# A change to a kernel

A Trainium2 kernel in raw Bass. Each change is traced through the code before it is run; then its result is given, and at the end why.

## The inputs

From the reference program:

~~~python
kernel_name = 'mk_perceiver_d2_seqx_r4_6875f8'
~~~

The reference program's inputs, by name, type and shape:

~~~text
x: float32 [2, 256, 256]
ctx_1024: float32 [2, 4096, 256]
L0_xattn_Wq: float32 [256, 512]
L0_xattn_Wk: float32 [256, 512]
L0_xattn_Wv: float32 [256, 512]
L0_xattn_Wo: float32 [512, 256]
L0_xattn_bo: float32 [256]
L0_attn_wq: float32 [256, 256]
L0_attn_wk: float32 [256, 256]
L0_attn_wv: float32 [256, 256]
L0_attn_wgq: float32 [256, 128]
L0_attn_wgk: float32 [256, 128]
L0_attn_wgv: float32 [256, 128]
L0_attn_r_out_w: float32 [128, 256]
L0_attn_gate_local_w: float32 [16, 16]
L0_attn_gate_remote_w: float32 [16, 16]
L0_attn_w_out: float32 [256, 256]
L0_ffn_gate_w: float32 [256, 8]
L0_ffn_w1: float32 [8, 256, 1024]
L0_ffn_b1: float32 [8, 1024]
L0_ffn_w2: float32 [8, 1024, 256]
L0_ffn_b2: float32 [8, 256]
L1_xattn_wq: float32 [256, 256]
L1_xattn_bq: float32 [256]
L1_xattn_wk: float32 [256, 256]
L1_xattn_bk: float32 [256]
L1_xattn_wv: float32 [256, 256]
L1_xattn_bv: float32 [256]
L1_xattn_wo: float32 [256, 256]
L1_xattn_bo: float32 [256]
L1_attn_w: float32 [256]
L1_attn_u: float32 [256]
L1_attn_mix_k: float32 [256]
L1_attn_mix_v: float32 [256]
L1_attn_mix_r: float32 [256]
L1_attn_Wk: float32 [256, 256]
L1_attn_Wv: float32 [256, 256]
L1_attn_Wr: float32 [256, 256]
L1_attn_Wo: float32 [256, 256]
L1_ffn_Wr: float32 [8, 256]
L1_ffn_W1: float32 [8, 256, 1024]
L1_ffn_W2: float32 [8, 1024, 256]
~~~

## The kernel

This version passes the check below. Parts that the changes do not touch are left out, as marked.

~~~python
import numpy as np
import concourse.bass as bass
from concourse import mybir
from contextlib import ExitStack
F32 = mybir.dt.float32
BF16 = mybir.dt.bfloat16
F32R = mybir.dt.float32r
U32 = mybir.dt.uint32
ALU = mybir.AluOpType
ACT = mybir.ActivationFunctionType
AX = mybir.AxisListType
B, S, D = 2, 256, 256
# ... lines 13 to 15 left out
CHUNK = 512
NCH = CTX // CHUNK
KT = CHUNK // 128
# ... lines 19 to 22 left out
UNITS = 4
CHUNKS = UNITS * NCH
LAG = NCH + 1
STEPS = CHUNKS + LAG
HPU0, HPU1 = 4, 8
TURNED = CHUNKS // 2
VRING = 10
ERING = LAG + 1
# ... lines 31 to 36 left out
def is_turned(g):
    return 0 <= g < CHUNKS and g // NCH % 2 == 0
def turned_up_to(g):
    return sum(is_turned(n) for n in range(g + 1))
def perceiver(nc, ins, out):
    ctx = ExitStack()
    with ctx:
# ... lines 44 to 63 left out
        def at(name, start, shape, dt=F32):
            return nc.alloc_sbuf_tensor_at(name, [128, *shape], dt, offset=base + 4 * start)
        arena = at("arena", 0, [20480])[:]
        q_hi, q_hh, q_lm = (at(f"q_{part}", 20480 + 4096 * n, [16, S], F32R) for n, part in enumerate(("hi", "hh", "lm")))
        c_hi, c_lo = (at(f"c_{part}", 32768 + 1024 * n, [2, CHUNK], F32R) for n, part in enumerate(("hi", "lo")))
        w_split = at("w_split", 34816, [4, 1024], F32R)
        wk_hi, wk_lo, wv_hi, wv_lo = (w_split[:, n, :].rearrange("p (f n) -> p f n", f=2) for n in range(4))
# ... lines 71 to 75 left out
        k0 = at("k0", 0, [LAG, HPU0, CHUNK], F32R)
        v0 = at("v0", 18432, [LAG, KT, 256])
        w0 = at("w0", 27648, [HPU0, CHUNK], F32R)
# ... lines 79 to 84 stand in the diff
        raw0 = at("raw0", 15360, [3, 2, 512])
        oT0 = qT
        wout0 = at("wout0", 34816, [4, D])
        c1 = [(at("c_hi1", 38912, [2, CHUNK], F32R), at("c_lo1", 43008, [2, CHUNK], F32R)), (c_hi, c_lo)]
        ef1 = at("ef1", 0, [ERING, 2, CHUNK], F32R)
        v1 = at("v1", 10240, [VRING, KT, 16, 17])
        st1 = at("st1", 21120, [4, CHUNK], F32R)
# ... lines 92 to 104 left out
        split_ctx = nc.dram_tensor("split_ctx", (B, NCH, 2, 128, 2 * CHUNK), F32).ap()
        bank = [ctx.enter_context(nc.psum_tensor(f"bank{i}", [128, 512], F32)) for i in (0, 1)]
        score = [ctx.enter_context(nc.psum_tensor(f"score{i}", [128, 1024], F32)) for i in range(2)]
# ... lines 108 to 115 left out
        set0 = phase("set0", "wk wv wq w0 whl qp q wo op res bias")
# ... lines 117 to 122 left out
            def n(self, key, count):
                return count + self.base[key]
# ... lines 125 to 133 left out
        CROSS = "ctx tr ch cl cw cr0 cr1 kp kh kl vp v ms red m mt mr md qh qs ql s p av st0 st1 st2 st3 acc accd d dc rd o ob"
        total0 = dict(ctx=16 * TURNED, tr=2 * TURNED, ch=2 * TURNED, cl=2 * TURNED, cw=32 * TURNED, cr0=16 * TURNED, cr1=16 * TURNED, kp=2 * CHUNKS, kh=2 * CHUNKS, kl=2 * CHUNKS,
                      vp=2 * CHUNKS, v=2 * CHUNKS, ms=8 * CHUNKS, red=8 * CHUNKS, m=UNITS, mt=UNITS, mr=UNITS, md=16 * UNITS,
# ... lines 137 to 139 left out
        a0 = Phase(cross_sems, {k: 0 for k in total0})
        a1 = Phase(cross_sems, total0)
        ln_counts = dict(var=1, std=1, xn=TT, tr=1, xT=2)
        ln_sems = {k: sem(f"ln_{k}") for k in ln_counts}
        LN = [Phase(ln_sems, {k: n * total for k, total in ln_counts.items()}) for n in range(6)]
# ... lines 145 to 151 stand in the diff
        def query_bank1(j):
            return score[0][:, 0:S] if j == 0 else mix[:, 0:S]
        def query_bank(j):
            return score[1][:, 512 * j:512 * j + S] if j < 2 else mix[:, 0:S]
        def values1(u, i):
# ... lines 157 to 162 stand in the diff
            if t // NCH % 2 == 0:
                return [(), (0, 1), (), (2, 3, 4, 5), (), (), (), ()], (4, 6), 3
            return [(), (0, 1), (), (2, 3), (4, 5), (), (), ()], (5, 7), 4
        def done0(t, use):
            kind, n = use[0], int(use[1:] or 0)
            if kind == "d":
                return ("dc", (t - LAG) // NCH) if t > LAG and (t - LAG) % NCH == 0 else None
            if kind == "m":
                return ("red", 8 * (t - 1) + n + 1) if LAG <= t <= CHUNKS else None
            if kind == "t":
                return ("cl", 2 * half_index(t + 1) + n + 1) if is_turned(t + 1) else None
            return ({"k": "kl", "v": "v"}[kind], 2 * t + n + 1) if 0 <= t < CHUNKS else None
        def done1(t, use):
            kind, n = use[0], int(use[1:])
            if kind == "m":
                return ("red", 16 * (t - 1) + n + 1) if LAG <= t <= CHUNKS else None
            if not 0 <= t < CHUNKS:
                return None
            if kind == "v":
# ... lines 182 to 191 stand in the diff
        def bank_of(a, t, use):
            return ring[place_of(a, t, use)]
        def freed(a, t, use):
            place, done = place_of(a, t, use), done0 if a is a0 else done1
            earlier = uses_of(a, t)[:uses_of(a, t).index(use)]
# ... lines 197 to 255 left out
        cm = once("cm", dict(a0="sp", a1="sp", b0="sp", b1="sp", h="pe", g="act", y="pe", yc="dve"), "lp t ex c xh xl pa pw pm pmc tr trc s res iota wr")
# ... lines 257 to 288 left out
        rw_y, rw_x = (at(f"rw_{k}", 3072 * n, [3, 2, B, S]) for n, k in enumerate("yx"))
        rw_k, rw_v, rw_uk, rw_sr, rw_no, rw_A, rw_A2, rw_B2, rw_num, rw_den, rw_out = (
            at(f"rw_{k}", 6144 + 1024 * n, [2, B, S]) for n, k in enumerate("k v uk sr no A A2 B2 num den out".split()))
        rw_o, rw_p, rw_q = (at(f"rw_{k}", 17408 + 1032 * n, [2, B, S + 1]) for n, k in enumerate("o p q".split()))
# ... lines 293 to 306 left out
        before = P[:, 3, 0:128]
        @program.sync
        def _(sp):
# ... lines 310 to 313 left out
            def cross0():
                a = a0
# ... lines 316 to 318 left out
                        sp.wait_ge(a["tr"], a.n("tr", 2 * half_index(g)))
                    sp.dma_start(c_in[:], chunks[half_index(g)]).then_inc(a["ctx"], 16)
                def store_split(g):
# ... lines 322 to 334 stand in the diff
                        sp.wait_ge(a["kl"], a.n("kl", 2 * g + 2))
                    if g:
                        sp.wait_ge(a["s"], a.n("s", 4 * (g - 1) + h + 1))
                    sp.dma_start(w0[0:64, h, :].bitcast(F32), k0[rows, g % LAG, h, :].bitcast(F32)).then_inc(a[f"st{h}"], 16)
                context(0)
                for n, w in ((1, "Wk"), (0, "Wq"), (2, "Wv")):
                    sp.dma_start(raw0[:, n, :, :], ins[f"L0_xattn_{w}"].rearrange("(f p) n -> p f n", p=128)).then_inc(set0[w.lower()], 16)
                sp.dma_start(row[0:1, 0:D], ins["L0_xattn_bo"].rearrange("(a n) -> a n", a=1)).then_inc(set0["bias"], 16)
                context(1)
# ... lines 344 to 349 stand in the diff
                    if is_turned(t + 2):
# ... lines 351 to 357 stand in the diff
                        sp.dma_start(wout0[:], ins["L0_xattn_Wo"].rearrange("(k p) n -> p k n", p=128)).then_inc(set0["wo"], 16)
                        attention_weights()
            def load_split1(g):
                a, (u, i) = a1, divmod(g, NCH)
                if g >= 2:
                    before_u, before_i = divmod(g - 2, NCH)
                    if before_u % 2 == 0:
                        sp.wait_ge(a["vp"], a.n("vp", values1(before_u, before_i) + 2))
                    else:
                        sp.wait_ge(a["kp"], a.n("kp", g - 1))
                for part in range(2):
                    sp.dma_start(c1[g % 2][part][:].rearrange("p f n -> p (f n)").bitcast(F32), split_ctx[u // 2, i, part]).then_inc(a[f"cr{g % 2}"], 16)
            def weights1():
                for n, w in enumerate(("w", "u", "mix_k", "mix_v", "mix_r")):
                    for f in range(2):
                        sp.dma_start(rw_vec[:, n, f:f + 1], ins[f"L1_attn_{w}"][128 * f:128 * f + 128].rearrange("(p a) -> p a", a=1)).then_inc(rw["w"], 16)
                for n, w in enumerate(("wq", "wk", "wv")):
                    sp.dma_start(nat1[:, n, :, :], ins[f"L1_xattn_{w}"].rearrange("(o p) n -> p o n", p=128)).then_inc(set1["w"], 16)
                sp.dma_start(wo_nat[:], ins["L1_xattn_wo"].rearrange("(o p) n -> p o n", p=128)).then_inc(set1["w"], 16)
                sp.wait_ge(a0["cw"], a0.n("cw", 32 * TURNED))
                load_split1(0)
                sp.dma_start(row[0:1, 0:D], ins["L1_xattn_bo"].rearrange("(a n) -> a n", a=1)).then_inc(set1["bias"], 16)
                for n, w in enumerate(("bq", "bk")):
# ... lines 381 to 389 left out
            def cross1():
                stage_free(3)
                for g in range(1, CHUNKS):
                    load_split1(g)
                    if g == LAG:
                        sp.wait_ge(set1["wop"], 2)
                        for n, w in enumerate(("Wk", "Wv", "Wr", "Wo")):
                            sp.dma_start(rw_nat[:, n], ins[f"L1_attn_{w}"].rearrange("(o p) n -> p o n", p=128)).then_inc(rw["w"], 16)
            def attention_weights():
                for n, w in enumerate(("wq", "wk", "wv")):
                    sp.dma_start(la_wqkv[:, n], ins[f"L0_attn_{w}"].rearrange("(f p) n -> p f n", p=128)).then_inc(la["w"], 16)
                for n, w in enumerate(("wgq", "wgk", "wgv")):
# ... lines 402 to 407 left out
                for n, w in enumerate(("gate_local_w", "gate_remote_w")):
# ... lines 409 to 459 left out
        def _(pool):
# ... lines 461 to 514 left out
            def cross1():
# ... lines 516 to 518 left out
                pool.memset(v1[:, :, :, :, 16:17], 1.0).then_inc(set1["ones"], 1)
                pool.wait_ge(set1["ones"], 1)
                def queries(u):
                    if u >= 2:
                        pool.wait_ge(a["s"], a.n("s", 8 * NCH * (u - 1)))
                    for k in range(4):
                        pool.wait_ge(a["qh"], a.n("qh", 8 * u + 2 * k + 2))
                        for block in (0, 2):
                            if u or k or block:
                                pool.wait_ge(a["qs"], a.n("qs", 8 * u + 2 * k + block // 2))
                            pool.tensor_copy(qs1[32 * block:32 * block + 32, u % 2, 2 * k:2 * k + 2, :],
                                             masked_queries1(u)[32 * k:32 * k + 32, 2 * k:2 * k + 2, :].bitcast(F32)).then_inc(a["qs"], 1)
                    pool.wait_ge(a["qs"], a.n("qs", 8 * u + 8))
                def stage_keys(g, k):
# ... lines 533 to 537 left out
                    for block, part in ((0, 0), (1, 0), (2, 1)):
                        pool.tensor_copy(st1[32 * block:32 * block + 32, k, :], ef1[rows, g % ERING, part, :].bitcast(F32)).then_inc(a[f"st{k}"], 16)
# ... lines 540 to 548 left out
                queries(0)
                high_queries(1)
                for g in range(CHUNKS):
                    if g % NCH == 2 and g // NCH + 1 < UNITS:
                        queries(g // NCH + 1)
# ... lines 554 to 618 left out
        def _(act):
# ... lines 620 to 628 left out
            def turned(n):
                ln = LN[n]
                act.wait_ge(ln["tr"], ln.n("tr", 1))
                act.activation(xnT[:, 0, :], bank[0][:], ACT.Copy).then_inc(ln["xT"], 1)
            def layer_norm(n):
                deviation(n)
                turned(n)
            def context_high(g, f):
                a = a0
# ... lines 638 to 644 stand in the diff
                for f in range(2):
                    context_high(0, f)
                act.wait_ge(set0["wk"], 16)
                act.activation(wk_hi, raw0[:, 1, :, :], ACT.Copy).then_inc(set0["w0"], 1)
                turned(0)
                act.wait_ge(set0["wv"], 16)
                act.activation(wv_hi, raw0[:, 2, :, :], ACT.Copy).then_inc(set0["w0"], 1)
            def cross0():
                a = a0
                def weights_of(u):
                    return unit_of(u)[1]
                def scaled_queries(j):
                    b, n = divmod(j, 4)
                    act.wait_ge(set0["qp"], j + 1)
                    act.activation(qT[:, n, S * b:S * b + S], query_bank(j), ACT.Copy, scale=64 ** -0.5).then_inc(set0["q"], 1)
                def queries(u, h):
                    b, half = unit_of(u)
                    rows = slice(64 * (h % 2), 64 * (h % 2) + 64)
                    act.wait_ge(set0["q"], min(2 * u + 2, 8))
                    if u == 3 and h == 0:
                        act.wait_ge(a["s"], a.n("s", 4 * NCH))
                    for dst in (slice(0, 64), slice(64, 128)):
                        act.activation(qh0[dst, u % 3, h, :], qT[rows, 2 * half + h // 2, S * b:S * b + S], ACT.Copy).then_inc(a["qh"], 1)
# ... lines 668 to 676 left out
                def keys(g, n):
                    src = bank_of(a, g, f"k{n}")
                    act.wait_ge(a["kp"], a.n("kp", 2 * g + n + 1))
                    act.activation(k0[0:64, g % LAG, 2 * n, :], src[0:64], ACT.Copy)
                    act.activation(k0[64:128, g % LAG, 2 * n + 1, :], src[64:128], ACT.Copy).then_inc(a["kh"], 1)
                def values(g, n):
                    act.wait_ge(a["vp"], a.n("vp", 2 * g + n + 1))
                    act.activation(v0[:, g % LAG, 2 * n:2 * n + 2, :].rearrange("p k d -> p (k d)"), bank_of(a, g, f"v{n}")[:],
                                   ACT.Copy).then_inc(a["v"], 1)
                def shift_row(u):
                    if u:
                        act.wait_ge(a["md"], a.n("md", 16 * u))
                    act.wait_ge(a["mt"], a.n("mt", u + 1))
                    act.activation(shift[0:8, :], score[1][0:8, 0:128], ACT.Copy).then_inc(a["mr"], 1)
                    act.wait_ge(a["mr"], a.n("mr", u + 1))
                    act.dma_start(ql0[64:65, u % 2, :, :].rearrange("a h q -> a (h q)").bitcast(F32), shift[0:8, :].bitcast(F32)).then_inc(a["md"], 16)
                def mixed(u):
                    b, half = unit_of(u)
                    act.wait_ge(a["av"], a.n("av", 2 * NCH * (u + 1)))
                    act.activation(oT0[:, 2 * half:2 * half + 2, S * b:S * b + S], mix[:].rearrange("p (n q) -> p n q", n=2),
                                   ACT.Copy).then_inc(a["ob"], 1)
                def sums(u):
                    act.wait_ge(a["d"], a.n("d", u + 1))
                    if u:
                        act.wait_ge(a["o"], a.n("o", u))
# ... lines 702 to 713 stand in the diff
                        for h in range(HPU0):
                            weights(g, h)
                    if t < CHUNKS:
                        for n in range(2):
                            keys(t, n)
                    if 1 <= t <= 6:
                        scaled_queries(t + 1)
                    if t % NCH == 0 and 0 < t <= CHUNKS:
# ... lines 722 to 733 stand in the diff
                act.activation(shift[0:1, 0:1], ones[0:1, 0:1], ACT.Sqrt)
                for n in range(3):
                    act.wait_ge(set1["wT"], n + 1)
                    pt = score[n // 2][:, 512 * (n % 2):512 * (n % 2) + 512]
                    if n == 2:
                        act.activation(wqT1[:], pt.rearrange("p (f n) -> p f n", f=2), ACT.Copy).then_inc(set1["wTc"], 1)
                    else:
                        hi = (wk_hi, wv_hi)[n]
                        act.activation(hi[:, :, 0:256], pt.rearrange("p (f n) -> p f n", f=2), ACT.Copy).then_inc(set1["w0"], 1)
            def cross1():
# ... lines 744 to 751 left out
                def keys(g):
                    half = unit_of(g // NCH)[1]
                    act.wait_ge(a["kp"], a.n("kp", g + 1))
                    act.activation(ef1[:, g % ERING, 0, :], bank_of(a, g, "k0")[:], ACT.Identity, bias=bias[:, 2 + half:3 + half]).then_inc(a["kh"], 1)
                def values(u, i, n):
                    count = values1(u, i) + n + 1
                    act.wait_ge(a["vp"], a.n("vp", count))
                    act.activation(v1[:, (NCH * (u // 2) + i) % VRING, 2 * n:2 * n + 2, :, 0:16],
                                   bank_of(a, NCH * u + i, f"v{n}")[:].rearrange("p (k h d) -> p k h d", k=2, h=16), ACT.Copy).then_inc(a["v"], 1)
                def shift_row(u):
                    if u:
                        act.wait_ge(a["md"], a.n("md", 16 * u))
                    act.wait_ge(a["mt"], a.n("mt", u + 1))
                    act.activation(shift[0:16, :], score[1][0:16, 0:128], ACT.Copy).then_inc(a["mr"], 1)
                    act.wait_ge(a["mr"], a.n("mr", u + 1))
                    act.dma_start(qs1[96:97, u % 2, :, :].rearrange("a h q -> a (h q)").bitcast(F32), shift[0:16, :].bitcast(F32)).then_inc(a["md"], 16)
                def mixed(u):
                    b, half = unit_of(u)
                    act.wait_ge(a["av"], a.n("av", 8 * NCH * (u + 1)))
                    act.activation(oT1[:, 2 * half:2 * half + 2, S * b:S * b + S], mix[:].rearrange("p (n q) -> p n q", n=2),
                                   ACT.Copy).then_inc(a["ob"], 1)
                def sums(u):
# ... lines 774 to 776 left out
                    act.activation(den1[:], score[1][:, 0:512].rearrange("p (n q) -> p n q", n=2), ACT.Copy).then_inc(a["dc"], 1)
                for t in range(STEPS):
                    g = t - LAG
                    u, i = divmod(t, NCH)
                    if g < 0:
                        keys(t)
                        if u % 2 == 0:
                            values(u, i, 0)
                            values(u, i, 1)
                        if t in (4, 5):
                            act.wait_ge(set1["wop"], t - 3)
                            act.activation(wout1[:, 2 * (t - 4):2 * (t - 4) + 2, :], mix[:].rearrange("p (k n) -> p k n", k=2), ACT.Copy).then_inc(set1["wTc"], 1)
                        if t == NCH:
                            shift_row(0)
# ... lines 791 to 796 left out
                    for n in range(8):
                        weights(g, n)
                        if t < CHUNKS:
                            if n == slots_of(t)[2] and (i or u % 2 == 0):
                                keys(t)
                            if i and n in (5, 7) and u % 2 == 0:
                                values(u, i, n // 2 - 2)
                    if i == 0:
                        if t <= CHUNKS:
                            shift_row(u - 1)
# ... lines 807 to 810 left out
                        if t < CHUNKS and u % 2 == 0:
                            values(u, i, 0)
                            values(u, i, 1)
            def local_attention():
                act.wait_ge(la["pd"], 1)
                for f in range(2):
                    act.wait_ge(la["pj"], 2 * f + 1)
                    act.activation(la_QT[:, f, :], score[f][:, 0:TOK], ACT.Copy).then_inc(la["pa"], 1)
                    act.wait_ge(la["pj"], 2 * f + 2)
                    act.activation(la_KT[:, f, WIN:], score[f][:, TOK:2 * TOK], ACT.Copy).then_inc(la["pa"], 1)
                    act.wait_ge(la["pa"], 3 * f + 1)
                    act.activation(la_Qm[:, 4 * f, :, 0, :], la_QT[:, f, :].rearrange("p (n q) -> p n q", q=WIN), ACT.Copy, scale=la_maskq[:, 0:1]).then_inc(la["pa"], 1)
                act.wait_ge(la["pj"], 5)
                act.activation(la_GQT[:], bank[2][:], ACT.Copy).then_inc(la["pa"], 1)
                act.wait_ge(la["gp"], 1)
                act.activation(la_gate[:], bank[3][:, 384:512].rearrange("p (n w a) -> p n w a", w=2, a=PAIRS), ACT.Sigmoid).then_inc(la["ga"], 1)
                for n in range(2):
                    act.wait_ge(la["pv"], 3 + n)
                    act.activation(la_V[:, 4 + 2 * n:6 + 2 * n, :, 0:HD], bank[2 + n][:].rearrange("p (w h d) -> p w h d", w=2, d=HD), ACT.Copy).then_inc(la["pa"], 1)
                def exponentials(n):
# ... lines 831 to 834 left out
                    for k in range(PAIRS):
                        part = la_S[:, n % 3, 128 * k:128 * k + 128]
                        last = act.activation(part, part, ACT.Exp, bias=la_m[:, n % 3, k:k + 1])
                    last.then_inc(la["e"], 1)
                def turned_context(n):
# ... lines 840 to 843 left out
                    act.activation(la_cT[:, blk // 2 % 2, :, WIN * (blk % 2):WIN * (blk % 2) + WIN],
                                   bank[1][:, 128 * (blk % 2):128 * (blk % 2) + 128].rearrange("p (r q) -> p r q", r=2), ACT.Copy).then_inc(la["ctc"], 1)
                exponentials(0)
                for n in range(len(LA_UNITS)):
# ... lines 848 to 851 left out
                    for k in range(2):
                        act.wait_ge(la["tr"], 2 * n + k + 1)
                        act.activation(la_PT[:, n % 2, 512 * k:512 * k + 512], bank[2 + k][:], ACT.Copy).then_inc(la["pt"], 1)
# ... lines 855 to 857 left out
            def dense_mixture():
                def high_w1(e):
                    act.wait_ge(em["w"], em.n("w", 16 * e + 16))
                    act.wait_ge(em["h"], em.n("h", FM * e))
                    act.activation(w1_hi, w1raw, ACT.Copy).then_inc(em["w1h"], 1)
                def expert(e, last=False):
                    for m in range(FM):
# ... lines 865 to 867 left out
                        if m == 1:
                            act.wait_ge(em["w2"], em.n("w2", 16 * e + 16))
                            act.wait_ge(em["y"], em.n("y", TT * e))
                            act.activation(w2_hi, w2raw, ACT.Copy).then_inc(em["w2h"], 1)
# ... lines 872 to 882 left out
            def rwkv():
# ... lines 884 to 887 left out
                for n in range(3):
                    for f in range(2):
                        act.activation(rw_y[:, n, f, :, 1:S], xt[:, f, :, 0:S - 1], ACT.Copy, scale=rw_rest[:, n, f:f + 1]).then_inc(rw["y"], 1)
                for m in range(2):
                    act.wait_ge(rw["pj"], m + 1)
                    act.activation(rw_k[:, m].rearrange("p b t -> p (b t)"), score[0][:, 512 * m:512 * m + 512], ACT.Copy).then_inc(rw["kv"], 1)
                    act.activation(rw_uk[:, m].rearrange("p b t -> p (b t)"), score[0][:, 512 * m:512 * m + 512], ACT.Identity, bias=rw_vec[:, 1, m:m + 1]).then_inc(rw["kv"], 1)
                for m in range(2):
                    act.wait_ge(rw["pj"], m + 3)
                    act.activation(rw_v[:, m].rearrange("p b t -> p (b t)"), score[1][:, 512 * m:512 * m + 512], ACT.Copy).then_inc(rw["kv"], 1)
# ... lines 898 to 907 left out
            def chunk_mixture():
                act.wait_ge(LN[5]["xn"], LN[5].n("xn", TT))
                act.activation(xn_hi, xn, ACT.Copy).then_inc(cm["xh"], 1)
                act.wait_ge(cm["t"], cm.n("t", 1))
                act.activation(tw[:, 1, :], tw[:, 0, :], ACT.Exp).then_inc(cm["ex"], 1)
                for n in range(4):
                    act.wait_ge(cm["pm"], cm.n("pm", n + 1))
                    act.activation(permT[:, n // 2, 512 * (n % 2):512 * (n % 2) + 512], score[n // 2][:, 512 * (n % 2):512 * (n % 2) + 512],
                                   ACT.Copy).then_inc(cm["pmc"], 1)
# ... lines 917 to 952 left out
        def _(pe):
# ... lines 954 to 961 left out
            def turn(g, f):
                a = a0
                if f == 0:
                    pe.wait_ge(a["ctx"], a.n("ctx", 16 * half_index(g) + 16))
                dst = place_free(a, g - 1, f"t{f}")
                for k in range(KT):
                    last = nc.tensor.transpose(dst[:, 128 * k:128 * k + 128], c_in[:, k, 128 * f:128 * f + 128], ident[:])
                last.then_inc(a["tr"], 1)
            def place_free(a, t, use):
                before_it = freed(a, t, use)
                if before_it:
                    pe.wait_ge(a[before_it[0]], a.n(*before_it))
                return bank_of(a, t, use)
            def three(dst, pairs):
                for n, (l, r) in enumerate(pairs):
                    last = mm(dst, l, r, start=(n == 0), stop=(n == len(pairs) - 1))
                return last
            def project(dst, cols_of_k, hi, lo, wk):
                (k_hi, k_lo), cols = wk, cols_of_k
                return three(dst, [(w[:, f, cols], v[:, f, :]) for f in range(2) for w, v in ((k_hi, hi), (k_hi, lo), (k_lo, hi))])
            def project_values(dst, k, hi, lo, cols):
                keys = slice(128 * k, 128 * k + 128)
                return three(dst, [(v[:, f, keys], w[:, f, cols]) for f in range(2) for v, w in ((hi, wv_hi), (hi, wv_lo), (lo, wv_hi))])
# ... lines 985 to 989 left out
            def cross0():
                a = a0
                def scores(g, h):
# ... lines 993 to 1001 left out
                    for k in range(KT):
                        o, keys = score[h % 2][:, S * k:S * k + S], slice(128 * k, 128 * k + 128)
                        mm(o, k0[:, g % LAG, h, keys], qh0[:, u % 3, h, :], start=True, stop=False)
                        last = mm(o, w0[0:65, h, keys], ql0[0:65, u % 2, h, :], start=False, stop=True)
                    last.then_inc(a["s"], 1)
                def maxima(g, h):
# ... lines 1008 to 1012 left out
                    early = g + 1 < LAG
                    if early and 4 * g + h >= 2:
                        pe.wait_ge(a["red"], a.n("red", 8 * g + 2 * h - 2))
                    for q in range(2):
                        dst = score[h % 2][:, 512 * q:512 * q + 512] if early else place_free(a, g + 1, f"m{2 * h + q}")[:]
                        mm(dst, qh0[:, u % 3, h, 128 * q:128 * q + 128], k0[:, g % LAG, h, :], start=True, stop=True).then_inc(a["ms"], 1)
                def mixture(g, n):
                    u, i = divmod(g, NCH)
                    if i == 0 and n == 0:
                        if u == 0:
                            pe.wait_ge(set0["q"], 8)
# ... lines 1024 to 1027 left out
                    for k in range(KT):
                        for j in range(2):
                            h = 2 * n + j
                            last = mm(mix[64 * j:64 * j + 64, S * n:S * n + S], v0[:, g % LAG, k, 64 * h:64 * h + 64],
                                      P[:, h, S * k:S * k + S], start=False, stop=False, skip_group_check=True, tile_position=(0, 64 * j))
                    last.then_inc(a["av"], 1)
                def keys(g, n):
                    half = unit_of(g // NCH)[1]
                    if n == 0 and is_turned(g):
                        pe.wait_ge(a["cl"], a.n("cl", 2 * half_index(g) + 2))
                    elif n == 0:
# ... lines 1039 to 1050 stand in the diff
                    if u:
                        pe.wait_ge(a["p"], a.n("p", 4 * NCH * u))
                    nc.tensor.transpose(score[1][0:8, 0:128], mneg[:, 0:8], ident[:]).then_inc(a["mt"], 1)
                def sums(u):
# ... lines 1055 to 1057 left out
                    dst = place_free(a, NCH * (u + 1) + LAG, "d")
                    for h in range(HPU0):
                        n, j = divmod(h, 2)
                        for k in range(2):
                            last = mm(dst[64 * j:64 * j + 64, S * n:S * n + S], ones[:, 0:64], sum0[:, h, S * k:S * k + S],
                                      start=(k == 0), stop=(k == 1), tile_position=(0, 64 * j))
                    last.then_inc(a["d"], 1)
                def queries(j):
                    b, n = divmod(j, 4)
                    if j > 2:
                        pe.wait_ge(set0["q"], j)
                    for f in range(2):
                        last = mm(query_bank(j), raw0[:, 0, f, 128 * n:128 * n + 128], xnT[:, f, S * b:S * b + S], start=(f == 0), stop=(f == 1))
                    last.then_inc(set0["qp"], 1)
                pe.wait_ge(set0["whl"], 1)
                for t in range(STEPS):
                    g = t - LAG
                    if t == 1:
                        pe.wait_ge(set0["q"], 2)
                    if g > 0 and g % NCH == 0:
                        sums(g // NCH - 1)
                    for h in range(HPU0):
                        if g >= 0:
                            scores(g, h)
                        if 1 <= t <= CHUNKS:
                            maxima(t - 1, h)
# ... lines 1084 to 1091 stand in the diff
                            keys(t, 1)
                        if t % NCH == 0 and t <= CHUNKS:
                            shift_row(t // NCH - 1)
                        mixture(g, 0)
                        mixture(g, 1)
                    if t == 0:
                        pe.wait_ge(set0["wq"], 16)
                        pe.wait_ge(LN[0]["xT"], LN[0].n("xT", 2))
                        queries(0)
# ... lines 1101 to 1112 stand in the diff
                pe.wait_ge(set0["bias"], 16)
                output(set0, a, oT0, wout0, sums)
            def output(setup, a, oT, wout, sums):
# ... lines 1116 to 1150 left out
            def cross1():
                a = a1
                def queries(j):
                    b, n = divmod(j, 2)
                    if j >= 2:
                        pe.wait_ge(set1["q"], j)
                    for f in range(2):
                        last = mm(query_bank1(j), wqT1[:, f, 128 * n:128 * n + 128], xnT[:, f, S * b:S * b + S], start=(f == 0), stop=(f == 1))
                    last.then_inc(set1["qp"], 1)
# ... lines 1160 to 1187 left out
                def maxima(g, h):
# ... lines 1189 to 1193 left out
                    early = g + 1 < LAG
                    if early and 8 * g + h >= 2:
                        pe.wait_ge(a["red"], a.n("red", 16 * g + 2 * h - 2))
                    for q in range(2):
                        dst = score[h % 2][:, 512 * q:512 * q + 512] if early else place_free(a, g + 1, f"m{2 * h + q}")[:]
                        mm(dst, masked_queries1(u)[:, h, 128 * q:128 * q + 128], ef1[:, g % ERING, 0, :], start=True, stop=True).then_inc(a["ms"], 1)
                def mixture(g, blocks):
                    u, i = divmod(g, NCH)
                    for n in blocks:
# ... lines 1203 to 1211 left out
                        for j in range(4):
                            h = 8 * (u % 2) + 4 * quad + j
                            last = mm(mix[32 * j:32 * j + 17, S * quad:S * quad + S], v1[:, (NCH * (u // 2) + i) % VRING, k, h, :],
# ... lines 1215 to 1217 left out
                def keys(g, products=range(6)):
                    half, (hi, lo) = unit_of(g // NCH)[1], c1[g % 2]
                    cols = slice(128 * half, 128 * half + 128)
                    for k in products:
                        f, (w, c) = k // 3, ((wk_hi, hi), (wk_hi, lo), (wk_lo, hi))[k % 3]
                        if k == 0:
                            pe.wait_ge(a[f"cr{g % 2}"], a.n(f"cr{g % 2}", 32 * (g // 2) + 32))
                            place_free(a, g, "k0")
                        last = mm(bank_of(a, g, "k0")[:], w[:, f, cols], c[:, f, :], start=(k == 0), stop=(k == 5))
                        if k == 5:
                            last.then_inc(a["kp"], 1)
                def values(g, n):
                    dst = place_free(a, g, f"v{n}")
                    for k in (2 * n, 2 * n + 1):
                        last = project_values(dst[:, 256 * (k % 2):256 * (k % 2) + 256], k, *c1[g % 2], slice(0, 256))
                    last.then_inc(a["vp"], 1)
                def shift_row(u):
                    pe.wait_ge(a["m"], a.n("m", u + 1))
                    if u:
                        pe.wait_ge(a["p"], a.n("p", 8 * NCH * u))
                    nc.tensor.transpose(score[1][0:16, 0:128], mneg[:, 0:16], ident[:]).then_inc(a["mt"], 1)
# ... lines 1239 to 1315 left out
            def local_attention():
                pe.wait_ge(la["w"], 432)
                pe.wait_ge(LN[1]["xT"], LN[1].n("xT", 2))
                def project(dst, pairs):
                    for k, (l, r) in enumerate(pairs):
                        last = mm(dst, l, r, start=(k == 0), stop=(k == len(pairs) - 1))
                    return last
                def values(n):
                    if n == 2:
                        pe.wait_ge(la["ga"], 1)
                    for k in range(2):
                        w = 2 * n + k
                        if w:
                            last = project(bank[n][:, 256 * k:256 * k + 256],
                                           [(xnT[:, f, WIN * (w - 1):WIN * (w + 1)], la_wqkv[:, 2, f, :]) for f in range(2)])
                        else:
                            for r in range(2):
                                for f in range(2):
                                    mm(bank[0][64 * r:64 * r + 64, 0:256], xnT[:, f, 0:WIN], la_wqkv[:, 2, f, :], start=(f == 0), stop=(f == 1), tile_position=(0, 64 * r))
                    last.then_inc(la["pv"], 1)
# ... lines 1336 to 1344 left out
                def scores(n):
                    kind, k = LA_UNITS[n]
                    dst = score[n % 2]
# ... lines 1348 to 1358 left out
                def turn(n):
                    pe.wait_ge(la["e"], n + 1)
                    for k in range(2):
                        if n:
                            pe.wait_ge(la["pt"], 2 * n - 1 + k)
                        else:
                            pe.wait_ge(la["pa"], 8 + k)
                        for j in range(4):
                            last = nc.tensor.transpose(bank[2 + k][:, 128 * j:128 * j + 128],
                                                       la_S[:, n % 3, 512 * k + 128 * j:512 * k + 128 * j + 128], ident[:])
                        last.then_inc(la["tr"], 1)
# ... lines 1370 to 1417 left out
                for f in range(2):
                    for w in range(2):
                        project(score[f][:, TOK * w:TOK * w + TOK], [(la_wqkv[:, w, k, 128 * f:128 * f + 128], xnT[:, k, :]) for k in range(2)]).then_inc(la["pj"], 1)
                project(bank[2][:], [(la_wg[:, 0, f, :], xnT[:, f, :]) for f in range(2)]).then_inc(la["pj"], 1)
# ... lines 1422 to 1493 left out
            def rwkv():
                pe.wait_ge(LN[4]["xT"], LN[4].n("xT", 2))
                for n in range(3):
                    for f in range(2):
                        pe.wait_ge(rw["mx"], 2 * n + f + 2)
                        for m in range(2):
                            dst = (score[0][:, 512 * m:512 * m + 512], score[1][:, 512 * m:512 * m + 512], bank[2 + m][:])[n]
# ... lines 1501 to 1512 left out
            def chunk_mixture():
# ... lines 1514 to 1525 left out
                for t in range(TT):
                    pe.wait_ge(cm["pa"], cm.n("pa", t + 1))
                    for n in range(4):
                        f, half = n // 2, n % 2
                        for part in (xn_hi, xn_lo):
                            last = mm(score[f][:, 512 * half:512 * half + 512], part[:, t, 128 * f:128 * f + 128],
                                      PA[:, t, 512 * half:512 * half + 512], start=(t == 0 and part is xn_hi),
                                      stop=(t == TT - 1 and part is xn_lo))
# ... lines 1534 to 1580 left out
            turn(0, 0)
            turn(0, 1)
# ... lines 1583 to 1603 left out
        def _(dve):
# ... lines 1605 to 1628 left out
                v.tensor_copy(xnT[:, 1, :], bank[1][:]).then_inc(ln["xT"], 1)
                dve.wait_ge(ln["xT"], ln.n("xT", 2))
            def layer_norm(n):
# ... lines 1632 to 1638 stand in the diff
                dve.wait_ge(a["ms"], a.n("ms", per_chunk * g + 2 * h + 2))
                v.tensor_reduce(mx[:, 0, g, 2 * h:2 * h + 2], score[h % 2][:].rearrange("p (q k) -> p q k", q=2), AX.X, ALU.max).then_inc(a["red"], 2)
            def low_weights(setup, n, lo, src, hi):
                dve.wait_ge(setup["w0"], n + 1)
                v.tensor_tensor(lo, src, hi.bitcast(F32), ALU.subtract).then_inc(setup["whl"], 1)
# ... lines 1644 to 1659 left out
            def cross0():
                a = a0
                def reduce(g, h):
                    u, i = divmod(g, NCH)
                    for q in range(2):
                        n = 2 * h + q
                        dve.wait_ge(a["ms"], a.n("ms", 8 * g + n + 1))
                        v.tensor_reduce(mx0[:, u % 2, i, n:n + 1], bank_of(a, g + 1, f"m{n}")[:], AX.X, ALU.max).then_inc(a["red"], 1)
# ... lines 1668 to 1672 left out
                def low_keys(g, n):
                    src = bank_of(a, g, f"k{n}")
                    dve.wait_ge(a["kh"], a.n("kh", 2 * g + n + 1))
                    v.tensor_tensor(k0[64:128, g % LAG, 2 * n, :], src[0:64], k0[0:64, g % LAG, 2 * n, :].bitcast(F32), ALU.subtract)
                    v.tensor_tensor(k0[0:64, g % LAG, 2 * n + 1, :], src[64:128], k0[64:128, g % LAG, 2 * n + 1, :].bitcast(F32),
                                    ALU.subtract).then_inc(a["kl"], 1)
                def low_queries(u, h):
                    b, half = unit_of(u)
                    rows = slice(64 * (h % 2), 64 * (h % 2) + 64)
# ... lines 1682 to 1704 left out
                        dve.wait_ge(a["accd"], a.n("accd", 2 * g + 1))
                        v.tensor_tensor(sum0[:, 3, :], sum0[:, 3, :], high, ALU.add).then_inc(a["accd"], 1)
                def context_of(g):
# ... lines 1708 to 1715 stand in the diff
                    for h in range(HPU0):
                        if LAG <= t <= CHUNKS:
# ... lines 1718 to 1728 stand in the diff
                        divide(a, g // NCH - 1, oT0, den0[:]).then_inc(a["o"], 1)
                    if g == CHUNKS - 1:
                        for h in (1, 2, 3):
                            last_sums(h)
                    elif g >= 0:
                        sums(g)
                    if is_turned(t + 1):
# ... lines 1736 to 1741 left out
                residual(set0)
# ... lines 1743 to 1746 left out
            def weights1():
                for n, (lo, hi) in enumerate(((wk_lo, wk_hi), (wv_lo, wv_hi))):
                    low_weights(set1, n, lo[:, :, 0:256], score[0][:, 512 * n:512 * n + 512].rearrange("p (f n) -> p f n", f=2), hi[:, :, 0:256])
            def cross1():
                a = a1
                def scaled_queries(j):
                    b, n = divmod(j, 2)
                    dve.wait_ge(set1["qp"], j + 1)
                    v.tensor_scalar(qT1[:, n, S * b:S * b + S], query_bank1(j), bias[:, n:n + 1], 16 ** -0.5, ALU.add, ALU.mult).then_inc(set1["q"], 1)
# ... lines 1756 to 1760 left out
                def low_queries(u, h):
                    b, half = unit_of(u)
                    rows = slice(32 * (h // 2), 32 * (h // 2) + 32)
# ... lines 1764 to 1768 left out
                def reduce(g, h):
                    u, i = divmod(g, NCH)
                    for q in range(2):
                        n = 2 * h + q
                        dve.wait_ge(a["ms"], a.n("ms", 16 * g + n + 1))
                        v.tensor_reduce(mx1[:, u % 2, i, n:n + 1], bank_of(a, g + 1, f"m{n}")[:], AX.X, ALU.max).then_inc(a["red"], 1)
# ... lines 1775 to 1779 left out
                def low_keys(g):
                    half = unit_of(g // NCH)[1]
                    dve.wait_ge(a["kh"], a.n("kh", g + 1))
                    v.scalar_tensor_tensor(out=ef1[:, g % ERING, 1, :], in0=bank_of(a, g, "k0")[:], scalar=bias[:, 2 + half:3 + half],
# ... lines 1784 to 1791 left out
                def finish_part(u, part, h):
                    b, half = unit_of(u)
                    den = den1[:].rearrange("p n q -> p (n q)")
                    if part == 1:
# ... lines 1796 to 1801 left out
                    if part == 2 and h % 4 == 1:
# ... lines 1803 to 1807 left out
                    if part == 3 and h % 4 == 1:
# ... lines 1809 to 1813 left out
                scaled_queries(0)
                high_queries(0)
                for t in range(STEPS):
                    g = t - LAG
                    u, i = divmod(t, NCH)
                    for h in range(HPU1):
                        if LAG <= t <= CHUNKS:
                            reduce(t - 1, h)
                        if 1 <= t < LAG:
                            reduce_early(a, mx1, 16, t - 1, h)
                        if (t < LAG and h == 1) or ((i or u % 2 == 0) and LAG <= t < CHUNKS and h == slots_of(t)[2] + 1):
# ... lines 1825 to 1827 left out
                    if 1 <= t <= 3:
                        scaled_queries(t)
# ... lines 1830 to 2147 left out
~~~

## The check

Each version is built for the chip and then run in the instruction-level simulator with its race detector on. The run must end, and the outputs must be finite and agree with the reference within bounds. A version can fail by a data race, a semaphore race, a deadlock, NaN or inf, wrong values, a read of memory that it has not written, or a refusal by the build. The simulator fills memory that was never written with NaN and refuses most reads of bytes that still belong to an earlier tile.

## Change 1, to the kernel above

~~~diff
--- before.py
+++ after.py
@@ -79,6 +79,7 @@
         sum0 = at("sum0", 29696, [HPU0, 512])
         qh0 = at("qh0", 31744, [3, HPU0, S], F32R)
         c_hi0, c_lo0 = c0 = [at(f"c_{part}0", 41984 + 1024 * n, [2, CHUNK], F32R) for n, part in enumerate(("hi", "lo"))]
+        c_first = [at(f"c_first_{part}", 46080 + 1024 * n, [2, CHUNK], F32R) for n, part in enumerate(("hi", "lo"))]
         ql0 = at("ql0", 48128, [2, HPU0, S], F32R)
         den0 = at("den0", 50176, [2, S])
         mx0 = at("mx0", 50688, [2, NCH, 8])
@@ -145,7 +146,8 @@
         ring = (bank[0], bank[2], bank[3])
         mix = bank[1]
         order0 = ["d", *(f"m{n}" for n in range(8)), "k0", "k1", "v0", "v1", "t0", "t1"]
-        place0 = {use: n % 3 for n, use in enumerate(order0)}
+        opening0 = ["k0", "k1", "t0", "t1", "v0", "v1"]
+        place0, opening_place0 = ({use: n % 3 for n, use in enumerate(order)} for order in (order0, opening0))
         order1 = [*(f"m{n}" for n in range(16)), "k0", "v0", "v1"]
         def output_bank(n):
             return bank[2 + n][:, 0:D] if n < 2 else score[0][:, 512 * (n - 2):512 * (n - 2) + D]
@@ -157,6 +159,8 @@
             return 2 * (NCH * (u // 2) + i)
         def masked_queries1(u):
             return qm1[:] if u % 2 == 0 else qm1b[:, :, 256:512]
+        def split0(g):
+            return c_first if g <= NCH and g % 2 == 0 else c0
         def slots_of(t):
             if t >= CHUNKS or t % (2 * NCH) == NCH:
                 return [()] * 8, (4, 6), 3
@@ -182,10 +186,12 @@
                 return ("v", values1(t // NCH, t % NCH) + n + 1) if t // NCH % 2 == 0 else None
             return ("kl", t + 1)
         def uses_of(a, t):
-            return order0 if a is a0 else order1
+            if a is a0:
+                return opening0 if 0 <= t < NCH else order0
+            return order1
         def place_of(a, t, use):
             if a is a0:
-                return place0[use]
+                return (opening_place0 if 0 <= t < NCH else place0)[use]
             if use[0] == "m":
                 return 1 + int(use[1:]) % 2
             return 0 if t >= LAG else {"k0": 0, "v0": 1, "v1": 2}[use]
@@ -322,13 +328,13 @@
                     u, i = divmod(g, NCH)
                     sp.wait_ge(a["cl"], a.n("cl", 2 * half_index(g) + 2))
                     for part in range(2):
-                        sp.dma_start(split_ctx[u // 2, i, part], c0[part][:].rearrange("p f n -> p (f n)").bitcast(F32)).then_inc(a["cw"], 16)
+                        sp.dma_start(split_ctx[u // 2, i, part], split0(g)[part][:].rearrange("p f n -> p (f n)").bitcast(F32)).then_inc(a["cw"], 16)
                 def load_split(g):
                     u, i = divmod(g, NCH)
-                    sp.wait_ge(a["vp"], a.n("vp", 2 * g))
+                    sp.wait_ge(a["vp"], a.n("vp", 2 * (g if g > NCH + 1 else g - 1)))
                     sp.wait_ge(a["cw"], a.n("cw", 32 * turned_up_to(g)))
                     for part in range(2):
-                        sp.dma_start(c0[part][:].rearrange("p f n -> p (f n)").bitcast(F32), split_ctx[u // 2, i, part]).then_inc(a[f"cr{g % 2}"], 16)
+                        sp.dma_start(split0(g)[part][:].rearrange("p f n -> p (f n)").bitcast(F32), split_ctx[u // 2, i, part]).then_inc(a[f"cr{g % 2}"], 16)
                 def stage_keys(g, h):
                     rows = slice(64 * (h % 2), 64 * (h % 2) + 64)
                     if h == 0:
@@ -344,6 +350,8 @@
                 store_split(0)
                 for t in range(STEPS):
                     g = t - LAG + 1
+                    if t == NCH:
+                        load_split(t + 1)
                     if 0 <= g < CHUNKS:
                         for h in range(HPU0):
                             stage_keys(g, h)
@@ -351,7 +359,7 @@
                         context(t + 2)
                     if is_turned(t + 1):
                         store_split(t + 1)
-                    if t + 1 < CHUNKS and not is_turned(t + 1):
+                    if t + 1 < CHUNKS and not is_turned(t + 1) and t != NCH:
                         load_split(t + 1)
                     if t == CHUNKS:
                         sp.wait_ge(a["vp"], a.n("vp", 2 * CHUNKS))
@@ -638,7 +646,7 @@
                 act.wait_ge(a["tr"], a.n("tr", 2 * half_index(g) + f + 1))
                 if f == 0 and is_turned(g - 1):
                     act.wait_ge(a["cw"], a.n("cw", 32 * turned_up_to(g - 1)))
-                act.activation(c_hi0[:, f, :], bank_of(a, g - 1, f"t{f}")[:], ACT.Copy).then_inc(a["ch"], 1)
+                act.activation(split0(g)[0][:, f, :], bank_of(a, g - 1, f"t{f}")[:], ACT.Copy).then_inc(a["ch"], 1)
             def weights0():
                 act.activation(bias[:, 0:TT], ones[:, 0:TT], ACT.Sqrt)
                 deviation(0)
@@ -702,12 +710,6 @@
                     act.activation(den0[:], bank[0][:].rearrange("p (n q) -> p n q", n=2), ACT.Copy).then_inc(a["dc"], 1)
                 for t in range(STEPS):
                     g = t - LAG
-                    if t == 1:
-                        scaled_queries(0)
-                        scaled_queries(1)
-                        act.wait_ge(set0["q"], 2)
-                        for h in range(HPU0):
-                            queries(0, h)
                     if g > 0 and g % NCH == 0:
                         sums(g // NCH - 1)
                     if g >= 0:
@@ -722,12 +724,27 @@
                         shift_row(t // NCH - 1)
                     if g >= 0 and g % NCH == NCH - 1:
                         mixed(g // NCH)
-                    if t < CHUNKS:
+                    if t == 0:
+                        scaled_queries(0)
+                        scaled_queries(1)
+                        queries(0, 0)
+                    if t < NCH:
+                        if is_turned(t + 1):
+                            for f in range(2):
+                                context_high(t + 1, f)
+                        values(t, 0)
+                        if t == 0:
+                            queries(0, 1)
+                        values(t, 1)
+                        if t == 0:
+                            queries(0, 2)
+                            queries(0, 3)
+                    elif t < CHUNKS:
                         for n in range(2):
                             values(t, n)
-                    if is_turned(t + 1):
-                        for f in range(2):
-                            context_high(t + 1, f)
+                        if is_turned(t + 1):
+                            for f in range(2):
+                                context_high(t + 1, f)
                     if t % NCH in (2, 3, 4, 5) and t // NCH + 1 < UNITS:
                         queries(t // NCH + 1, t % NCH - 2)
             def weights1():
@@ -1039,12 +1056,12 @@
                         pe.wait_ge(a[f"cr{g % 2}"], a.n(f"cr{g % 2}", 32 * (half_index(g) // 2) + 32))
                     dst = place_free(a, g, f"k{n}")
                     tile = 128 * (2 * half + n)
-                    project(dst[:], slice(tile, tile + 128), *c0, (wk_hi, wk_lo)).then_inc(a["kp"], 1)
+                    project(dst[:], slice(tile, tile + 128), *split0(g), (wk_hi, wk_lo)).then_inc(a["kp"], 1)
                 def values(g, n):
                     half = unit_of(g // NCH)[1]
                     dst = place_free(a, g, f"v{n}")
                     for k in (2 * n, 2 * n + 1):
-                        last = project_values(dst[:, 256 * (k % 2):256 * (k % 2) + 256], k, *c0, slice(256 * half, 256 * half + 256))
+                        last = project_values(dst[:, 256 * (k % 2):256 * (k % 2) + 256], k, *split0(g), slice(256 * half, 256 * half + 256))
                     last.then_inc(a["vp"], 1)
                 def shift_row(u):
                     pe.wait_ge(a["m"], a.n("m", u + 1))
@@ -1084,8 +1101,6 @@
                         if g < 0 and h:
                             if h < 3:
                                 keys(t, h - 1)
-                            if h == 3 and t == NCH:
-                                shift_row(0)
                     if g >= 0:
                         if t < CHUNKS:
                             keys(t, 0)
@@ -1101,12 +1116,17 @@
                         queries(1)
                     if 1 <= t <= 6:
                         queries(t + 1)
+                    if t < NCH and is_turned(t + 1):
+                        turn(t + 1, 0)
+                        turn(t + 1, 1)
                     if t < CHUNKS:
                         if t == 0:
                             pe.wait_ge(set0["whl"], 2)
                         values(t, 0)
+                        if t == NCH:
+                            shift_row(0)
                         values(t, 1)
-                    if is_turned(t + 1):
+                    if t >= NCH and is_turned(t + 1):
                         turn(t + 1, 0)
                         turn(t + 1, 1)
                 pe.wait_ge(set0["wo"], 16)
@@ -1632,7 +1652,7 @@
                 normalise(n)
                 turned(n)
             def context_low(g, f):
-                a, (hi, lo) = a0, c0
+                a, (hi, lo) = a0, split0(g)
                 dve.wait_ge(a["ch"], a.n("ch", 2 * half_index(g) + f + 1))
                 v.tensor_tensor(lo[:, f, :], bank_of(a, g - 1, f"t{f}")[:], hi[:, f, :].bitcast(F32), ALU.subtract).then_inc(a["cl"], 1)
             def reduce_early(a, mx, per_chunk, g, h):
@@ -1708,8 +1728,8 @@
                     for f in range(2):
                         context_low(g, f)
                 context_of(0)
+                low_weights(set0, 0, wk_lo, raw0[:, 1, :, :], wk_hi)
                 turned(0)
-                low_weights(set0, 0, wk_lo, raw0[:, 1, :, :], wk_hi)
                 low_weights(set0, 1, wv_lo, raw0[:, 2, :, :], wv_hi)
                 for t in range(STEPS):
                     g = t - LAG
@@ -1718,11 +1738,11 @@
                             reduce(t - 1, h)
                         if 1 <= t < LAG:
                             reduce_early(a, mx0, 8, t - 1, h)
-                        if t < LAG and h in (1, 2):
+                        if t < NCH and h in (1, 2):
                             low_keys(t, h - 1)
                     if t % NCH == 0 and 0 < t <= CHUNKS:
                         maximum(t // NCH - 1)
-                    if LAG <= t < CHUNKS:
+                    if NCH <= t < CHUNKS:
                         low_keys(t, 0)
                         low_keys(t, 1)
                     if g > 0 and g % NCH == 0:
~~~

### Trace

1. The hunks in order.
 - Allocation: `c_first` is added at words 46080 to 48128, just below `ql0` at 48128.
 - Ring: `opening0` and `opening_place0` are added for steps 0 to 7.
 - `split0(g)`: selects `c_first` for even g up to NCH, else `c0`.
 - `uses_of`/`place_of`: the order and place now depend on t.
 - SP: `store_split` and `load_split` use `split0`; the `vp` wait is looser; chunk 9's load moves ahead of `stage_keys` at t = 8.
 - ACT: `context_high` writes `split0(g)[0]`; queries move from t = 1 to t = 0; `context_high` precedes values for t < 8.
 - PE: keys and values read `split0(g)`; `shift_row(0)` moves between the values of t = 8; turns precede values for t < 8.
 - DVE: `context_low` uses `split0`; the first `low_weights` moves ahead of `turned(0)`; `low_keys` of t = 8 moves after `maximum(0)`.

2. Constants. `v0` spans 18432 to 27648, which is 9216 words, and each slot is 4*256 = 1024, so LAG = 9, NCH = 8, CHUNKS = 32, STEPS = 41. Turned chunks are 0 to 7 and 16 to 23.

3. Space. `c_lo0` ends at 44032 and `ql0` starts at 48128. Whatever else sits at 46080 is among lines left out. The printed names `c0`, `ql0`, `qh0` and `w_split` do not meet `c_first`.

4. Ring places. The ring is (`bank[0]`, `bank[2]`, `bank[3]`). Opening: k0→0, k1→1, t0→2, t1→0, v0→1, v1→2. PE issues keys, turns, values at each of steps 0 to 7, matching `opening0`. For t = -1, `order0` still holds, so `turn(0, ·)` uses places 1 and 2 (t0 index 13, t1 index 14).
 - Step 0: `turn(1,0)` in place 2 follows t1 of t = -1, `cl` 2. `turn(1,1)` in place 0 follows k0, `kl` 1. `values(0,0)` in place 1 follows k1, `kl` 2. `values(0,1)` in place 2 follows t0, `cl` 3.
 - Step 1: k0 follows t1, `cl` 4; k1 follows v0, `v` 1; t0 follows v1, `v` 2.
 Each of these comes earlier in the ACT or DVE program than anything depending on it. The tail of `freed` is left out; these are the answers its visible part leads to.

5. Does `context_high(2)` overwrite `c_first` while chunk 0 is still used? It waits `tr` 5, incremented by `turn(2,0)`, which PE issues after `values(0, ·)`. The Trainium skill's TensorE page says matmuls complete in program order, so PE's reads are over. The store is covered by `cw` 32*turned_up_to(1) = 64. This closes. Chunk 6 to chunk 8 is similar: `load_split(8)` waits `vp` 14, the end of `values(6,1)`, the last reader of `c_first`, and `cw` 256.

6. Does `load_split(9)` hit `c0` too early? g = 9 is not above NCH + 1, so it waits `vp` 16, the end of `values(7,1)`, the last reader of `c0`. For g = 10 the wait is `vp` 20, the end of chunk 9. Skipping t = 8 in the later branch avoids loading chunk 9 twice, so the `cr1` counts stay right.

7. Can step 8 deadlock? PE issues `keys(8,0)` (`kl` 15), `keys(8,1)` (`v` 15), `maxima(7,h)`, `values(8,0)` in place 2 (`v` 16), then `shift_row(0)` waiting `m` 1. DVE reduces chunk 7, runs `maximum(0)`, then `low_keys(8, ·)`, which need only `kh` from ACT's keys. `values(8,1)` in place 0 needs `kl` 17, after `maximum(0)`. ACT's `shift_row(0)` needs `mt`, which PE gives before that. There is no cycle.

8. Queries at t = 0. ACT `scaled_queries(0)` and `(1)` wait `qp` 1 and 2, which PE gives before `turn(1,0)`. `queries(0,0)` waits `q` 2, which those copies raise. PE at t = 1 still waits `q` 2 before `maxima` touches `score[1]`.

9. DVE reorder. Before the change the order was `context_of(0)`, `turned(0)`, `low_weights(set0, 0, ...)`. The tail of DVE's `turned` is `v.tensor_copy(xnT[:, 1, :], bank[1][:]).then_inc(ln["xT"], 1)` and `dve.wait_ge(ln["xT"], ln.n("xT", 2))`. So `whl` = 1 used to imply that both layer-norm copies had finished, including ACT's `act.activation(xnT[:, 0, :], bank[0][:], ACT.Copy)`. Now `whl` = 1 comes before that wait. Who relied on it?

10. PE's gate to the loop is `pe.wait_ge(set0["whl"], 1)`. At t = 0, h = 1 it runs `keys(0, 0)`, whose destination is place 0, `bank[0]`. Its waits are `cl` ≥ 2 and `place_free(a, 0, "k0")`. At t = -1, the only uses with a done event are t0 and t1, in places 1 and 2, so nothing guards place 0. The printed `done0` has no entry for the layer norm at all. `pe.wait_ge(LN[0]["xT"], LN[0].n("xT", 2))` stands after the h loop, before `queries(0)`, which is too late for the keys.

11. Do the remaining waits order ACT's read by another way? ACT's order in `weights0` is `context_high(0, ·)`, `wk_hi` with `w0` += 1, then `turned(0)`, which reads `bank[0]`. `whl` 1 depends on `w0` ≥ 1, raised before `turned(0)`. `cl` 2 depends on `ch` 2, raised earlier still. Neither follows the `bank[0]` read. That PE itself wrote the layer-norm transposes earlier orders only PE against PE.

12. Could a left-out line close it? The transposes must be issued before `cross0`, since the printed t = 0 code has none before `queries(0)`. Lines 1583 to 1603 are left out and could in principle wait on `xT`. On the printed lines, nothing orders the read against the write.

13. Consequence. PE starts a matmul into `bank[0]` while ACT may still be reading it: a write after read over the same bytes and quadrants. The Trainium skill's PSUM page says a TensorE write and a ScalarE read in one bank and quadrant at the same time are a collision that hardware does not arbitrate. ACT's 512-column copy may often finish within DVE's 1024-element subtract, so values could come out right, but no semaphore makes that an order.

14. `keys(0,1)` goes to `bank[2]`, and DVE's layer-norm read is of `bank[1]`, first rewritten by `queries(2)` after the `xT` wait. Only `bank[0]` is exposed.

15. Weighing. The double buffer, the new ring order, the loads and step 8 close. The moved `low_weights` removes the only printed order between ACT's `bank[0]` read in `turned(0)` and PE's `keys(0, 0)`. It is met in the first step, ahead of anything else, and a detector that checks ordering should report it. The forecast is a data race on `bank[0]`.

Verdict before the run: it fails with a data race (chance of passing: 14 in 100).

### Result

The version failed with a data race.

~~~text
PsumBankConflict: PSUM bank conflict (core 0): PE WRITE(bank0) and the earlier Activation READ(bank0) both use PSUM bank 0, partitions 0-31, and nothing orders them: the earlier instruction is Activation instruction #6 and engine PE is only synchronized with Activation instructions through #5.
Prior Instruction I-2390 : ACT Activation wait:S[ln_tr]>=1 out=[dt.float32@P_59_set+1024:[[4096, 128], [1, 512]]] in=[dt.float32@bank0_set:[[512, 128], [1, 512]], 0, 1, 0] func=ActivationFunctionType.Copy  update:S[ln_xT]++1
Current Instruction I-4827 :  PE Matmult wait:S[x_cl]>=2 out=[dt.float32@bank0_set:[[512, 128], [1, 512]]] in=[dt.float32r@c_first_hi_67_set:[[1024, 128], [1, 512]], dt.float32r@w_split_55_set:[[4096, 128], [1, 128]]] start_tensor_calc=True stop_tensor_calc=False tile_size=(128, 128) tile_position=(0, 0) 
~~~

## Trying a fix

Step 10 found this fault. The PE `Matmult` waiting `x_cl` ≥ 2 and reading `c_first_hi` is `keys(0, 0)`. Activation instruction #6, waiting `ln_tr` ≥ 1 and raising `ln_xT`, is `turned(0)`; PE is ordered only through #5. PE needs the `xT` wait before its loop.

~~~diff
--- before.py
+++ after.py
@@ -1088,4 +1088,5 @@
                     last.then_inc(set0["qp"], 1)
                 pe.wait_ge(set0["whl"], 1)
+                pe.wait_ge(LN[0]["xT"], LN[0].n("xT", 2))
                 for t in range(STEPS):
                     g = t - LAG
~~~

Count 2 takes in both layer-norm copies, so `keys(0, 0)` follows the read of `bank[0]`, and the order that `whl` 1 used to imply returns. ACT and DVE reach `turned(0)` without needing any product of the PE loop, and the transposes precede it, so no cycle appears. The early `low_weights` stays. The main risk is a second fault, in the new ring order or in space at word 46080, that this early stop hid. Chance of passing: 77 in 100.

The patched version passed the check.

The pass confirms that the order restored before `keys(0, 0)` is enough for the check; the patched version was not run on a chip. The patch cures the fault. It gives up letting the first keys start before the layer-norm copies end, and count 2 also waits for DVE's copy of `bank[1]`. Count 1 would not do: both engines raise `xT` by 1, so the first increment could be DVE's while ACT still reads `bank[0]`. The forecast's "the transposes precede it" rests on left-out lines. The later `xT` wait before `queries(0)` is now redundant. No run tested a single hunk alone.

## Why change 1 failed

The deciding rule is the message's, and the Trainium skill's PSUM page agrees: a TensorE write and a ScalarE read of one bank and quadrant must be ordered. By that page a chip where they overlap raises `PSUM_COLLISION`, and the read mostly gets wrong data (not run).

In the passing kernel `k0` also sat in `bank[0]` (index 9, 9 % 3 = 0). There the protection was DVE's own wait for `xT` 2 ahead of its first `whl` increment. The ring change did not bring the two uses together; the moved `low_weights` removed what stood between them.

The trace in hindsight. Steps 9 to 11 decided it.

Two side steps hold false words. Step 4: "PE issues keys, turns, values at each of steps 0 to 7"; `is_turned(8)` is false (8 // 8 % 2 = 1), so of these steps turns run at 0 to 6 only. Step 7 lists `keys(8,0)` and `keys(8,1)` ahead of `maxima(7,h)`; the h loop issues `maxima(7,0)` and `maxima(7,1)` before `keys(8,0)`. Its values `kl` 15, `v` 15, `v` 16 and `kl` 17 recount correctly.

Step 12's doubt about left-out PE lines is settled: none orders the pair. Step 3 on space and the tail of `freed` in step 4 rested on left-out lines; the patched version keeps `c_first` and the new ring order, and passed.

To carry over. When a producer's increment is moved ahead of a wait on its engine, list what consumers of that semaphore gained through the wait, and find another order for each access that relied on it. Here that access was PE's first write to a PSUM bank that another engine read before.
